# A change to a kernel

A Trainium2 kernel in raw Bass. Each change is traced through the code before it is run; then its result is given, and at the end why.

## The kernel

This version passes the check below. Parts that the changes do not touch are left out, as marked.

~~~python
import concourse.bass as bass
from concourse import mybir
from contextlib import ExitStack
FFN_ROWS = 256
def ffn_tiles(tokens, experts):
    return (2 * tokens + experts * (FFN_ROWS - 1)) // FFN_ROWS
def decoder_layer(nc, x, ctx_in, w_in, w_out, ln_g, ln_b, ln1_g, ln1_b, ln2_g, ln2_b,
                  w_q, w_kv, w_o, expert_w, w_g, b_g, rot_cos, rot_sin, batch_of, eye,
                  before, expert_ids, region_base, row_ids, tile_ids, x_rows, y_rows, out):
    F32 = mybir.dt.float32
    BF16 = mybir.dt.bfloat16
    I32 = mybir.dt.int32
# ... lines 13 to 17 left out
    P = 128
    BT = P // S
    NT = B // BT
# ... lines 21 to 30 left out
    N = B * S
    E = w_g.shape[1]
# ... lines 33 to 35 left out
    T = FFN_ROWS
    TB = T // P
    CAP = N + T
    NF = ffn_tiles(N, E)
    ROW = D + 2
    RING, W_RING, X_SLOTS = 4, 7, 8
    ZT = 4
    NZ = NT // ZT
    HALF = NT // 2
    AHEAD_TILES = 16
# ... lines 46 to 52 stand in the diff
    x_t = x.rearrange("(t b) s d -> t (b s) d", b=BT)
    ctx_t = ctx_in.rearrange("(t b) s d -> t (b s) d", b=BT)
    out_z = out.rearrange("(t b) s d -> t (b s) d", b=BT)
    ctx = ExitStack()
    with ctx:
        def sb(name, shape, dt=F32):
            return ctx.enter_context(nc.sbuf_tensor(name, shape, dt))
        def pb(name):
            return ctx.enter_context(nc.psum_tensor(name, [P, 512], F32))
        def sem(name):
            return ctx.enter_context(nc.semaphore(name))
        ident = sb("ident", [P, P])
# ... lines 65 to 67 left out
        m_half = sb("m_half", [P, ZT])
# ... lines 69 to 141 left out
        ones_row = sb("ones_row", [P, LISTS])
        eids = sb("eids", [P, E])
        rbase = sb("rbase", [P, E])
        rids = sb("rids", [P, NT, 2], I32)
# ... lines 146 to 154 left out
        den_i = sb("den_i", [P, 2, 1])
        picked = sb("picked", [P, 2, 2, E])
        mask = sb("mask", [P, 2, E], BF16)
        seen = sb("seen", [P, 2, E], BF16)
        pos_all = sb("pos_all", [P, 2, E])
        pos_sel = sb("pos_sel", [P, 2, 2, E])
        pos_f = sb("pos_f", [P, 2, 2])
        pos_i = sb("pos_i", [P, 2, 2], I32)
        routed = sb("routed", [P, 2, 2, ROW])
# ... lines 164 to 175 stand in the diff
        row_step = sb("row_step", [P, 2, LISTS])
        past = sb("past", [P, 2, LISTS])
        past_step = sb("past_step", [P, 2, LISTS])
        row_sum = sb("row_sum", [P, 2])
        list_f = sb("list_f", [P, 2])
        base_f = sb("base_f", [P, 2])
        base_i = sb("base_i", [P, 2], I32)
        list_i = sb("list_i", [P, 2], I32)
        exw_i = sb("exw_i", [P, 2], I32)
# ... lines 185 to 187 left out
        f_x = sb("f_x", [P, X_SLOTS, TB, ROW])
# ... lines 189 to 191 left out
        f_yb = wqT[:, 0:2 * TB].rearrange("p (q b) d -> p q b d", q=2)
        f_y = wvT[:].rearrange("p (q b) d -> p q b d", q=RING)
        e_y = t_flat.rearrange("p (q s c d) -> p q s c d", q=RING, s=2, c=ZT)
        e_z = [probs[:, 0], probs[:, 1], probs_n[:, 0], probs_n[:, 1]]
        e_out = value_w[:].rearrange("p (q c) d -> p q c d", c=ZT)
        e_st = sb("e_st", [P, RING, ZT, 6])
        e_mv = sb("e_mv", [P, RING, ZT, 2])
        e_ve = sb("e_ve", [P, RING, ZT])
        e_rs = sb("e_rs", [P, RING, ZT])
        e_nm = sb("e_nm", [P, RING, ZT])
        eps_ln = sb("eps_ln", [P, ZT])
        eps_l2 = sb("eps_l2", [P, ZT])
        eps_out = sb("eps_out", [P, ZT])
# ... lines 205 to 231 left out
        e_zp = [bank[:].rearrange("p (c d) -> p c d", c=ZT) for bank in (ps_s[0], ps_s[1], ps_pT, ps_a)]
        F_H = [ps_s, [ps_pT, ps_a]]
        F_Y = [ps_t[:, 0:TB * D], ps_o[:, 0:TB * D]]
# ... lines 235 to 252 left out
        prep_act = sem("prep_act")
        prep_dve = sem("prep_dve")
        x_in = [sem(f"x_in{q}") for q in range(X_RING)]
        c_in = [sem(f"c_in{q}") for q in range(X_RING)]
        names = """in_stats in_moments in_eps in_rstd x_hat_done c_hat_done xT_ps xnT_done xn_full_done xnT_lo_done qkv_ps qkv_done sq_done
        qk_eps qk_rstd rot_step kvp_done pick_done at_ps yT_done wo_ps
        neg_top_done g_lat_set kv_ps z1_done z1_stats z1_moments z1_eps z1_rstd x1_done l_hat_done
        kv_hi_done kv_lo_done kvT_ps kvT_done lT_done u_ps u_done s_ps max_done exp_done inv_done p_done pT_ps pT_hi_done pT_lo_done
        t_ps t_done o_ps z2_done z2_stats z2_moments z2_eps z2_rstd x2_done
        x2T_ps x2T_done gate_ps logits_done gexp_done top_done top_at_done den_i_done
        weight_done atf_done picked_done mask_done seen_done rows_kept rids_kept rank_ps pos_all_done pos_sel_done pos_f_done
        pos_done pad_ready tab tab_ready f_xT_ps f_xT_hi_done f_xT_lo_done f_w1_hi_done f_w1_lo_done f_h_ps f_h_done f_y_ps f_yb_done f_y_done
        e_sum_done e_stats e_moments e_eps e_rstd e_nm_done e_out_done""".split()
        (in_stats, in_moments, in_eps, in_rstd, x_hat_done, c_hat_done, xT_ps, xnT_done, xn_full_done, xnT_lo_done, qkv_ps, qkv_done, sq_done,
         qk_eps, qk_rstd, rot_step, kvp_done, pick_done, at_ps, yT_done, wo_ps,
         neg_top_done, g_lat_set, kv_ps, z1_done, z1_stats, z1_moments, z1_eps, z1_rstd, x1_done, l_hat_done,
         kv_hi_done, kv_lo_done, kvT_ps, kvT_done, lT_done, u_ps, u_done, s_ps, max_done, exp_done, inv_done,
         p_done, pT_ps, pT_hi_done, pT_lo_done, t_ps, t_done, o_ps, z2_done, z2_stats, z2_moments, z2_eps, z2_rstd,
         x2_done, x2T_ps, x2T_done, gate_ps, logits_done, gexp_done,
         top_done, top_at_done, den_i_done, weight_done, atf_done, picked_done, mask_done, seen_done, rows_kept,
         rids_kept, rank_ps, pos_all_done, pos_sel_done, pos_f_done, pos_done, pad_ready, tab,
         tab_ready, f_xT_ps, f_xT_hi_done, f_xT_lo_done, f_w1_hi_done, f_w1_lo_done, f_h_ps, f_h_done, f_y_ps, f_yb_done, f_y_done, e_sum_done, e_stats,
         e_moments, e_eps, e_rstd, e_nm_done, e_out_done) = [sem(n) for n in names]
        s_out = [sem(f"s_out{q}") for q in range(RING)]
        x_routed = [sem("x_routed0"), sem("x_routed1")]
        PAD_RING = 4
        pad_filled = [sem(f"pad_filled{q}") for q in range(PAD_RING)]
        dump_filled = sem("dump_filled")
        f_in = [sem(f"f_in{q}") for q in range(X_SLOTS)]
        fw_in = [sem(f"fw_in{q}") for q in range(W_RING)]
        y_routed = [sem(f"y_routed{q}") for q in range(RING)]
        e_in = [sem(f"e_in{q}") for q in range(RING)]
        def count(n):
            return max(n, 0) if isinstance(n, int) else n
# ... lines 287 to 318 left out
        def prep_kept(at):
            if at in DVE_JOBS:
                return prep_dve, DVE_JOBS.index(at) + 1
            return prep_act, ACT_JOBS.index(at) + 1
        block = ctx.enter_context(nc.Block())
        @block.sync
        def _(sp):
            def load(j):
                q = j % X_RING
                sp.wait_ge(z1_done, count(j - (X_RING - 1)))
                sp.wait_ge(c_hat_done, count(j - (X_RING - 1)))
                sp.dma_start(x_raw[:, q:q + 1, :], x_t[one(j), :, :].rearrange("t p d -> p t d")).then_inc(x_in[q], 16)
                sp.dma_start(c_raw[:, q:q + 1, :], ctx_t[one(j), :, :].rearrange("t p d -> p t d")).then_inc(c_in[q], 16)
            sp.dma_start(ident[:], eye).then_inc(s_ident, 16)
            load(0)
            load(1)
            sp.dma_start(wq_raw[:], w_q).then_inc(s_wq, 16)
            sp.dma_start(wkv_raw[:, 0:H * HD], w_kv[:, 0:H * HD]).then_inc(s_wk, 16)
            load(2)
            load(3)
            sp.dma_start(wkv_raw[:, H * HD:2 * H * HD], w_kv[:, H * HD:2 * H * HD]).then_inc(s_wv, 16)
            sp.dma_start(wo_raw[:], w_o.rearrange("(c p) n -> p c n", p=P)).then_inc(s_wo, 16)
            sp.dma_start(tri[:], before).then_inc(s_place, 16)
            sp.dma_start(eids[:], expert_ids).then_inc(s_place, 16)
            sp.dma_start(rbase[:], region_base).then_inc(s_place, 16)
            sp.dma_start(tids[0:NF], tile_ids.rearrange("o i -> i o")).then_inc(s_place, 16)
            sp.wait_ge(pad_ready, 2)
            pad_rows = pad_row[:].rearrange("p (o d) -> p o d", o=1).to_broadcast([P, TB, ROW])
            sp.dma_start(x_rows[E * CAP:E * CAP + T, :].rearrange("(b p) d -> p b d", p=P), pad_rows).then_inc(dump_filled, 16)
# ... lines 348 to 350 left out
            def clear(n):
                q = n % PAD_RING
                sp.wait_ge(pad_filled[q], 16 * (n // PAD_RING))
                sp.dma_start(regions[n * P:(n + 1) * P], pad_row[:].rearrange("p (o d) -> p o d", o=1).to_broadcast([P, E, ROW])
# ... lines 355 to 359 left out
            periods(sp, period)
# ... lines 361 to 364 left out
            def rows_in(i):
                k, q = part_of(i), i % X_SLOTS
                base = sp.value_load(base_i[i:i + 1, k:k + 1], min_val=0, max_val=E * CAP)
                if i >= X_SLOTS:
                    sp.wait_ge(y_routed[(i - X_SLOTS) % RING], 16 * TB * ((i - X_SLOTS) // RING + 1))
                sp.dma_start(f_x[:, q], x_rows[bass.ds(base, T), :].rearrange("(p b) d -> p b d", p=P)).then_inc(f_in[q], 16)
            def weights_in(i):
                k, q = part_of(i), i % W_RING
                e = sp.value_load(exw_i[i:i + 1, k:k + 1], min_val=0, max_val=E - 1)
                if i < 3:
                    sp.wait_ge(s_ps, UNITS * (NT - 2))
                elif i < W_RING:
                    sp.wait_ge(s_ps, UNITS * NT)
                else:
                    sp.wait_ge(f_y_ps, i - (W_RING - 1))
                    sp.wait_ge(f_yb_done, i - (W_RING - 1))
                sp.dma_start(f_w[q].rearrange("p (o f) -> p o f", o=1),
                             expert_w[bass.ds(e, 1), :, :].rearrange("e p f -> p e f")).then_inc(fw_in[q], 16)
# ... lines 383 to 391 stand in the diff
            sp.wait_ge(tab_ready, 1)
            for i in range(3):
                rows_in(i)
            for i in range(3):
                weights_in(i)
            for i in range(3, NF):
                if i == AHEAD_TILES:
                    sp.wait_ge(tab_ready, 2)
                    for s in x_routed:
                        sp.wait_ge(s, 16 * NT)
                    for q, s in enumerate(pad_filled):
                        sp.wait_ge(s, 16 * len(range(q, CAP // P, PAD_RING)))
                    sp.wait_ge(dump_filled, 16)
                rows_in(i)
                weights_in(i)
                if i in IN_AT:
                    last_in(IN_AT.index(i))
# ... lines 409 to 416 stand in the diff
                sp.wait_ge(s_out[q], 16 * (NZ // RING))
        @block.gpsimd
        def _(pool):
            nc.gpsimd.memset(m_half[:], -0.5).then_inc(half_set, 1)
            nc.gpsimd.memset(eps_ln[:], EPS_LN).then_inc(half_set, 1)
            nc.gpsimd.memset(eps_out[:], 4 * EPS_LN).then_inc(half_set, 1)
            nc.gpsimd.memset(eps_l2[:], EPS_L2).then_inc(half_set, 1)
            nc.gpsimd.memset(eps_x1[:, 0:1], EPS_LN / 4).then_inc(half_set, 1)
            nc.gpsimd.memset(eps_x1[:, 1:2], EPS_LN * EPS_LN / (4 * (1 + EPS_LN))).then_inc(half_set, 1)
            nc.gpsimd.iota(rids[:].rearrange("p (g c) s -> p g c s", c=ZT), pattern=[[2 * ZT * P, NZ], [1, ZT], [ZT, 2]],
                           base=0, channel_multiplier=2 * ZT).then_inc(half_set, 1)
# ... lines 428 to 436 left out
            def scale(t, k):
                n, sl = t * 4 + k, k % 2
                pool.wait_ge(inv_done, n + 1)
                pool.wait_ge(pT_ps, count(n - 1))
# ... lines 441 to 467 left out
            def x_low(j):
# ... lines 469 to 471 left out
                nc.gpsimd.tensor_tensor(xnT_lo[:, q], xn_full[:, q], xnT_hi[:, q].bitcast(F32), ALU.subtract).then_inc(xnT_lo_done, 1)
            def ctx_hat(j):
                q = j % 2
                pool.wait_ge(in_rstd, j + 1)
                pool.wait_ge(kvT_ps, count(j - 1))
                nc.gpsimd.tensor_scalar(c_hat[:, q], c_raw[:, j % X_RING], mv_in[:, q, 1, 0:1], rs_in[:, q, 1:2],
                                        ALU.subtract, ALU.mult).then_inc(c_hat_done, 1)
            def latent_hat(j):
                q = j % 2
                pool.wait_ge(z1_rstd, j + 1)
                nc.gpsimd.tensor_scalar(l_hat[:, q], z1[:, q], mv_z1[:, q, 0:1], rs_z1[:, q, 1:2],
                                        ALU.subtract, ALU.mult).then_inc(l_hat_done, 1)
# ... lines 484 to 536 left out
            def result_out(i):
                q = i % RING
                pool.wait_ge(f_y_done, TB * (i + 1))
                for b in range(TB):
                    settle(pool)
                    pool.indirect_dma_start(
                        out=y_rows, out_offset=bass.IndirectOffsetOnAxis(ap=f_x[:, i % X_SLOTS, b, D + 1:D + 2].bitcast(U32), axis=0),
                        in_=f_y[:, q, b], in_offset=None, bounds_check=2 * N - 1, oob_is_err=False).then_inc(y_routed[q], 16)
            def sum_rows(g):
                q = g % RING
                pool.wait_ge(e_in[q], 16 * (g // RING + 1))
                pool.wait_ge(e_out_done, count(ZT * g - ZT * (RING - 1)))
                nc.gpsimd.tensor_tensor(e_z[q], e_y[:, q, 0], e_y[:, q, 1], ALU.add).then_inc(e_sum_done, 1)
            def out_rstds(g):
                q = g % RING
                rstd(e_mv[:, q, :, 1], e_ve[:, q], e_rs[:, q], eps_out, e_moments, ZT * (g + 1), e_eps, e_rstd, g)
            z2_rstds(NT - 2)
# ... lines 554 to 560 stand in the diff
                    z2_rstds(NT - 1)
                if i == 1:
                    for sl in range(2):
                        route(NT - 3, (NT - 3) % 2, sl)
                if i == 5:
                    for j in range(NT - 2, NT):
                        for sl in range(2):
# ... lines 568 to 575 stand in the diff
        def _(act):
            act.dma_start(win_raw[:], w_in.rearrange("(c p) d -> p c d", p=P)).then_inc(s_win, 16)
            act.dma_start(wout_raw[:], w_out).then_inc(s_win, 16)
            act.dma_start(gcol[:], ln_g.rearrange("(p o) -> p o", o=1)).then_inc(s_norm, 16)
            act.dma_start(bcol[:], ln_b.rearrange("(p o) -> p o", o=1)).then_inc(s_norm, 16)
            act.dma_start(cosb[:], rot_cos).then_inc(s_rot, 16)
            act.dma_start(sinb[:], rot_sin).then_inc(s_rot, 16)
            act.dma_start(member[:], batch_of).then_inc(s_rot, 16)
            def keep_prepared(at):
# ... lines 585 to 619 left out
            def keep_rows(j):
                act.wait_ge(kv_ps, j + 1)
                act.wait_ge(t_ps, count(4 * (j - 3)))
# ... lines 623 to 629 left out
            def exps(t, k):
                n, sl = t * 4 + k, k % 2
                act.wait_ge(max_done, n + 1)
                act.wait_ge(p_done, count(n - 1))
# ... lines 634 to 637 left out
            def round_pT(t, k):
                m, ss = t * 4 + (k - 1), (k - 1) % 2
                act.wait_ge(pT_ps, m + 1)
                act.wait_ge(t_ps, count(m - 1))
# ... lines 642 to 658 left out
            def upper_weights(i):
                act.wait_ge(fw_in[i % W_RING], 16 * (i // W_RING + 1))
                act.wait_ge(f_h_ps, count((i - 1) * (FC // 2)))
                nc.scalar.activation(f_w1_hi[:, i % 2], f_w[i % W_RING][:, 0:F], ACT.Copy).then_inc(f_w1_hi_done, 1)
            def upper_rows(i):
                act.wait_ge(f_xT_ps, i + 1)
                act.wait_ge(f_h_ps, count((i - 1) * (FC // 2)))
                nc.scalar.activation(f_xT_hi[:, i % 2], F_XT, ACT.Copy).then_inc(f_xT_hi_done, 1)
# ... lines 667 to 732 left out
            def gelus(i):
                act.wait_ge(fw_in[i % W_RING], 16 * (i // W_RING + 1))
                for c in range(FC):
                    act.wait_ge(f_h_ps, i * (FC // 2) + (c // 2 + 1))
                    if c == 0:
                        act.wait_ge(f_y_ps, count(i - 1))
                    nc.scalar.activation(f_h[:, i % 2, c], F_H[i % 2][c // 2][:, (c % 2) * T:(c % 2 + 1) * T], ACT.Gelu,
                                         bias=f_w[i % W_RING][:, B1_AT + c:B1_AT + c + 1]).then_inc(f_h_done, 1)
            def norm_out(g):
                q = g % RING
                z = e_z[q] if g < HALF_GROUPS else e_zp[q]
                act.wait_ge(e_nm_done, g + 1)
                act.wait_ge(s_out[q], 16 * (g // RING))
                for c in range(ZT):
                    nc.scalar.activation(e_out[:, q, c], z[:, c], ACT.Identity, scale=e_rs[:, q, c:c + 1],
                                         bias=e_nm[:, q, c:c + 1]).then_inc(e_out_done, 1)
            def store_out(g):
                q = g % RING
                act.wait_ge(e_out_done, ZT * g + ZT)
                settle(act)
                act.dma_start(out_z[bass.ds(g * ZT, ZT), :, :].rearrange("t p d -> p t d"), e_out[:, q]).then_inc(s_out[q], 16)
            keep_t(NT, 0, NT % 2)
            round_pT(NT, 0)
# ... lines 756 to 762 stand in the diff
                if i < NF:
                    gelus(i)
                if i == 0:
                    keep_x2T(NT - 2)
                if i == 3:
                    keep_x2T(NT - 1)
# ... lines 769 to 778 stand in the diff
        @block.vector
        def _(dve):
            nc.vector.memset(pad_row[:, 0:D + 1], 0.0).then_inc(pad_ready, 1)
            nc.vector.memset(pad_row[:, D + 1:D + 2].bitcast(I32), 2 * N).then_inc(pad_ready, 1)
            nc.vector.memset(ones[:], 1.0).then_inc(pad_ready, 1)
            nc.vector.memset(ones_row[:], 1.0).then_inc(pad_ready, 1)
            nc.vector.memset(list_at[:, 0], 0.0).then_inc(pad_ready, 1)
            nc.vector.memset(list_row[:, 1, LISTS:LISTS + 1], float(E * CAP)).then_inc(pad_ready, 1)
            nc.vector.memset(seen[:, 0], 0.0).then_inc(seen_done, 1)
            def keep_prepared(at):
                kind, g, dst = jobs[at]
                bank = job_bank(at)
                if kind == "m":
                    dve.wait_ge(prep_act, ACT_JOBS.index(at) + 1)
                    nc.vector.scalar_tensor_tensor(heads_of(g, score_lo[:]), bank[:].rearrange("p (c d) -> p c d", c=4), QS_SCALE,
                                                   heads_of(g, score_hi[:]).bitcast(F32), ALU.mult, ALU.subtract).then_inc(prep_dve, 1)
# ... lines 795 to 811 left out
            def in_hats(j):
                dve.wait_ge(in_rstd, j + 1)
                nc.vector.tensor_scalar(x_hat[:, j % 2], x_raw[:, j % X_RING], mv_in[:, j % 2, 0, 0:1], rs_in[:, j % 2, 0:1],
                                        ALU.subtract, ALU.mult).then_inc(x_hat_done, 1)
# ... lines 816 to 860 left out
            def x1_norm(j):
                dve.wait_ge(z1_rstd, j + 1)
                nc.vector.tensor_scalar(rows[:, j % ROWS_RING], z1[:, j % 2], mv_z1[:, j % 2, 0:1], rs_z1[:, j % 2, 0:1],
                                        ALU.subtract, ALU.mult).then_inc(x1_done, 1)
            def rows_low(j):
                dve.wait_ge(kv_hi_done, j + 1)
                nc.vector.tensor_tensor(kv_lo[:, j % KV_RING], KV_BACK.rearrange("p (b d) -> p b d", b=BT),
                                        kv_hi[:, j % KV_RING].bitcast(F32), ALU.subtract).then_inc(kv_lo_done, 1)
            def split_latents(j):
# ... lines 870 to 872 left out
                nc.vector.tensor_tensor(lT_lo[:, pair, l].rearrange("p (b s) -> p b s", s=S), kvT[:, c3, 0:4:2],
                                        lT_hi[:, pair, l].bitcast(F32).rearrange("p (b s) -> p b s", s=S),
                                        ALU.subtract).then_inc(lT_done, 1)
            steps = [0]
            def then(ins):
                steps[0] += 1
                ins.then_inc(tab, 1)
                dve.wait_ge(tab, steps[0])
            def keep_counts(n):
                then(nc.vector.tensor_copy(cnt_f[:, n, 0], B_COUNT))
                then(nc.vector.tensor_scalar(cnt_f[:, n, 1], B_COUNT, float(T - 1), None, ALU.add))
            def count_tiles(n):
                then(nc.vector.tensor_copy(cnt_i[:, n], cnt_f[:, n]))
                then(nc.vector.tensor_scalar(nt_i[:, n], cnt_i[:, n], T.bit_length() - 1, None, ALU.arith_shift_right))
                then(nc.vector.tensor_copy(nt_f[:, n], nt_i[:, n]))
            def half_lists():
# ... lines 889 to 894 stand in the diff
                at = list_at[:, 0:lists].rearrange("p l e -> p (l e)")
                then(nc.vector.tensor_tensor_scan(list_end[:, n, 0:m], ones_row[:, 0:m], length, 0.0, ALU.mult, ALU.add))
                then(nc.vector.tensor_tensor(list_off[:, n, 0:m], at, list_end[:, n, 0:m], ALU.subtract))
                then(nc.vector.tensor_tensor(list_off[:, n, 0:m], list_off[:, n, 0:m], length, ALU.add))
                then(nc.vector.scalar_tensor_tensor(list_row[:, n, 0:m].rearrange("p (l e) -> p l e", e=E),
                                                    list_off[:, n, 0:m].rearrange("p (l e) -> p l e", e=E), float(T),
                                                    rbase[:].rearrange("p (o e) -> p o e", o=1).to_broadcast([P, lists, E]),
                                                    ALU.mult, ALU.add))
            def tile_rows(n, m):
                then(nc.vector.tensor_tensor(row_step[:, n, 0:m], list_row[:, n, 1:m + 1], list_row[:, n, 0:m], ALU.subtract))
                then(nc.vector.tensor_scalar(past[0:NF, n, 0:m], list_end[0:NF, n, 0:m], tids[0:NF, 0:1], None, ALU.is_le))
                then(nc.vector.tensor_tensor(past_step[0:NF, n, 0:m], past[0:NF, n, 0:m], row_step[0:NF, n, 0:m], ALU.mult))
                then(nc.vector.tensor_reduce(row_sum[0:NF, n:n + 1], past_step[0:NF, n, 0:m], axis=AX.X, op=ALU.add))
                then(nc.vector.tensor_reduce(list_f[0:NF, n:n + 1], past[0:NF, n, 0:m], axis=AX.X, op=ALU.add))
            def tile_table(n):
                then(nc.vector.tensor_scalar(base_f[0:NF, n:n + 1], row_sum[0:NF, n:n + 1], tid_rows[0:NF, 0:1], float(E * CAP),
                                             ALU.add, ALU.min))
                then(nc.vector.tensor_copy(base_i[0:NF, n:n + 1], base_f[0:NF, n:n + 1]))
                then(nc.vector.tensor_copy(list_i[0:NF, n:n + 1], list_f[0:NF, n:n + 1]))
                nc.vector.tensor_scalar(exw_i[0:NF, n:n + 1], list_i[0:NF, n:n + 1], E - 1, None,
                                        ALU.bitwise_and).then_inc(tab_ready, 1)
            def rest_rows(i):
                dve.wait_ge(f_xT_hi_done, i + 1)
                if i < 2:
                    dve.wait_ge(u_ps, UNITS * NT)
                dve.wait_ge(f_h_ps, count((i - 1) * (FC // 2)))
                nc.vector.tensor_tensor(f_xT_lo[:, i % 2], F_XT, f_xT_hi[:, i % 2].bitcast(F32), ALU.subtract).then_inc(f_xT_lo_done, 1)
            def rest_weights(i):
                dve.wait_ge(f_w1_hi_done, i + 1)
                dve.wait_ge(f_h_ps, count((i - 1) * (FC // 2)))
                nc.vector.tensor_tensor(f_w1_lo[:, i % 2], f_w[i % W_RING][:, 0:F], f_w1_hi[:, i % 2].bitcast(F32),
                                        ALU.subtract).then_inc(f_w1_lo_done, 1)
            def period(t, c, part=None):
                p = c % 2
                p3, p2, p1 = (p + 3) % 2, p, (p + 1) % 2
                def row_max(k):
                    n, sl = t * 4 + k, k % 2
                    dve.wait_ge(s_ps, n + 1)
                    dve.wait_ge(exp_done, count(n - 1))
# ... lines 934 to 939 left out
                def keep_pT(k):
                    m, ss = t * 4 + (k - 1), (k - 1) % 2
                    dve.wait_ge(pT_hi_done, m + 1)
                    nc.vector.tensor_tensor(pT_lo[:, ss], ps_pT[:], pT_hi[:, ss].bitcast(F32), ALU.subtract).then_inc(pT_lo_done, 1)
# ... lines 944 to 955 left out
                def x2_norm():
                    dve.wait_ge(z2_rstd, t - 1)
                    nc.vector.tensor_scalar(rows[:, (t - 2) % ROWS_RING], z2[:, p], mv_z2[:, p, 0:1], rs_z2[:, p, 0:1],
                                            ALU.subtract, ALU.mult).then_inc(x2_done, 1)
# ... lines 960 to 991 left out
                def route_rows():
                    dve.wait_ge(x_routed[p], (t - (p + 4)) * 16)
                    dve.wait_ge(den_i_done, t - 3)
                    nc.vector.tensor_scalar(routed[:, p, :, D], gexp[:, p], den_i[:, p, 0:1], 2.0,
                                            ALU.mult, ALU.mult).then_inc(weight_done, 1)
                    dve.wait_ge(x2_done, t - 3)
                    settle(dve)
                    nc.vector.tensor_copy(routed[:, p, :, 0:D],
                                          rows[:, one((t - 4) % ROWS_RING), :].to_broadcast([P, 2, D])).then_inc(rows_kept, 1)
                    nc.vector.tensor_copy(routed[:, p, :, D + 1:D + 2].bitcast(I32).rearrange("p s o -> p o s"),
# ... lines 1002 to 1009 stand in the diff
                    nc.vector.tensor_tensor(pos_sel[:, p], picked[:, p], pos_all[:, p:p + 1].to_broadcast([P, 2, E]),
                                            ALU.mult).then_inc(pos_sel_done, 1)
                def place_sum():
                    dve.wait_ge(pos_sel_done, t - 3)
                    nc.vector.tensor_reduce(pos_f[:, p], pos_sel[:, p], axis=AX.X, op=ALU.add).then_inc(pos_f_done, 1)
                def place_int():
                    dve.wait_ge(pos_f_done, t - 3)
                    dve.wait_ge(x_routed[p], (t - (p + 4)) * 16)
# ... lines 1018 to 1136 left out
                if on(t, -3):
                    gate_mask()
                if on(t, -4):
                    place_int()
                if t == NT - 1:
                    rest_rows(0)
                if unit_on(t, 2):
                    keep_pT(3)
                if t == NT - 1:
# ... lines 1146 to 1153 stand in the diff
                    list_rows(0, 1)
                if t == HALF + 7:
                    tile_rows(0, E - 1)
                if t == HALF + 8:
                    tile_table(0)
            def stats(j):
                dve.wait_ge(c_hat_done, count(j - 1))
                in_sums(j)
                in_mean(j, 0)
# ... lines 1163 to 1181 left out
            nc.vector.tensor_tensor(winT_lo[:], banks[0][:, 0:3 * D], winT_hi[:].bitcast(F32), ALU.subtract).then_inc(win_kept, 1)
# ... lines 1183 to 1227 left out
            nc.vector.tensor_scalar(tid_rows[0:NF], tids[0:NF], float(T), None, ALU.mult).then_inc(pad_ready, 1)
# ... lines 1229 to 1234 left out
            def result(i):
                q = i % RING
                dve.wait_ge(f_y_ps, i + 1)
                dve.wait_ge(f_y_done, count(TB * i - TB))
                nc.vector.tensor_tensor(f_yb[:, i % 2], F_Y[i % 2].rearrange("p (b d) -> p b d", d=D),
                                        f_w[i % W_RING][:, B2_AT:B2_AT + D].rearrange("p (o d) -> p o d", o=1).to_broadcast([P, TB, D]),
                                        ALU.add).then_inc(f_yb_done, 1)
                dve.wait_ge(y_routed[q], 16 * TB * (i // RING))
                dve.wait_ge(f_yb_done, i + 1)
                for b in range(TB):
                    nc.vector.scalar_tensor_tensor(f_y[:, q, b], f_yb[:, i % 2, b], f_x[:, i % X_SLOTS, b, D:D + 1],
                                                   f_x[:, i % X_SLOTS, b, 0:D], ALU.mult, ALU.add).then_inc(f_y_done, 1)
            def ffn(i):
                if i + 1 < NF:
                    rest_rows(i + 1)
                    rest_weights(i + 1)
                if i:
                    result(i - 1)
            def out_stats(g):
                q = g % RING
                z = e_z[q] if g < HALF_GROUPS else e_zp[q]
                dve.wait_ge(e_sum_done, g + 1)
                for c in range(ZT):
                    nc.vector.bn_stats(e_st[:, q, c], z[:, c]).then_inc(e_stats, 1)
                for c in range(ZT):
                    dve.wait_ge(e_stats, g * ZT + (c + 1))
                    settle(dve)
                    nc.vector.bn_aggr(e_mv[:, q, c], e_st[:, q, c]).then_inc(e_moments, 1)
            def out_shift(g):
                q = g % RING
                dve.wait_ge(e_rstd, g + 1)
                nc.vector.scalar_tensor_tensor(e_nm[:, q], e_mv[:, q, :, 0], -1.0, e_rs[:, q], ALU.mult, ALU.mult).then_inc(e_nm_done, 1)
            period(NT, 0, "z2")
            period(NT, 0, "gate")
# ... lines 1269 to 1289 left out
            ffn(5)
            period(NT + 2, 2, "seen")
            period(NT + 2, 2, "place")
            ffn(6)
            period(NT + 3, 3, "seen")
            period(NT + 3, 3, "place")
            period(NT + 1, 1, "inverse")
            period(NT + 2, 2, "inverse")
            period(NT + 2, 2, "rows")
# ... lines 1299 to 1321 stand in the diff
                    out_shift(g - 1)
            out_shift(NZ - 1)
        @block.tensor
        def _(pe):
            pe.wait_ge(s_ident, 16)
            pe.wait_ge(s_win, 32)
            def prepare(at):
                kind, what, _ = jobs[at]
                bank = job_bank(at)
# ... lines 1331 to 1350 left out
                for c in range(4):
                    o = bank[:, c * P:(c + 1) * P]
                    if kind in ("in", "t"):
                        last = nc.tensor.transpose(o, what[c], ident[:])
# ... lines 1355 to 1362 left out
            def score(t, k, c):
# ... lines 1364 to 1368 left out
                pe.wait_ge(exp_done, count(n - 1))
# ... lines 1370 to 1389 left out
            def turn_probs(t, k):
# ... lines 1391 to 1393 left out
                for j in range(UP):
                    last = nc.tensor.transpose(ps_pT[:, j * P:(j + 1) * P], probs_n[:, ss, j], ident[:])
# ... lines 1396 to 1407 left out
            def latents_part(n):
                pair = n // 8 % 2
                if n % 4 == 0:
                    tiles = min(n // 4 + 2, NT) if n >= 8 else 2
                    pe.wait_ge(lT_done, tiles)
                    pe.wait_ge(kvT_done, 3 * tiles)
                pe.wait_ge(u_done, n if n >= 8 else count(n - 1))
# ... lines 1415 to 1423 left out
            def turn_x(j):
                pe.wait_ge(x_hat_done, j + 1)
                pe.wait_ge(z1_done, count(j if j >= FILL else j - 1))
                nc.tensor.transpose(A_XT(j), x_hat[:, j % 2], ident[:]).then_inc(xT_ps, 1)
# ... lines 1428 to 1433 left out
            def turn_queries(j):
                pe.wait_ge(kvp_done, j + 1)
                pe.wait_ge(pick_done, j + 1)
                nc.tensor.transpose(A_QT(j), qkv[:, j % 2, 0:D], ident[:])
# ... lines 1438 to 1441 left out
            def turn_latents(j):
# ... lines 1443 to 1445 left out
                nc.tensor.transpose(KVT(j)[:, 0:P], l_hat[:, j % 2], ident[:])
                last = nc.tensor.transpose(KVT(j)[:, P:2 * P], c_hat[:, j % 2], ident[:])
                last.then_inc(kvT_ps, 1)
            def turn_rows_back(j):
                pe.wait_ge(kv_lo_done, min(j, 2))
                for b in range(BT):
                    last = nc.tensor.transpose(KV_BACK[:, b * D:(b + 1) * D],
                                               kvT[:, j % 4, 2 * b:2 * b + 2].rearrange("p n s -> p (n s)"), ident[:])
                last.then_inc(kv_ps, 1)
            def gate(t):
                pe.wait_ge(x2T_done, t - 2)
                nc.tensor.matmul(B_GATE, x2T[:, (t - 3) % 2], wg_sb[:], start=True, stop=True).then_inc(gate_ps, 1)
            def rank(t):
                q = t % 2
                pe.wait_ge(mask_done, t - 3)
                pe.wait_ge(seen_done, t - 3)
# ... lines 1462 to 1468 stand in the diff
            def turn_x2(t):
                pe.wait_ge(x2_done, t - 1)
                pe.wait_ge(pos_all_done, count(t - 3))
                pe.wait_ge(kv_lo_done, min(t + 3, NT))
                nc.tensor.transpose(B_XT, rows[:, (t - 2) % ROWS_RING], ident[:]).then_inc(x2T_ps, 1)
            def rowsT(i):
                pe.wait_ge(f_in[i % X_SLOTS], 16 * (i // X_SLOTS + 1))
                if i == 0:
                    pe.wait_ge(u_done, UNITS * NT)
                pe.wait_ge(f_xT_lo_done, i)
                for b in range(TB):
                    last = nc.tensor.transpose(F_XT[:, b * P:(b + 1) * P], f_x[:, i % X_SLOTS, b, 0:D], ident[:])
                last.then_inc(f_xT_ps, 1)
            def period(t, c):
                p = c % 2
                for k in range(UNITS):
# ... lines 1485 to 1515 left out
                    if k == 1 and on(t, 2):
                        pe.wait_ge(logits_done, count(t - 2))
# ... lines 1518 to 1581 left out
            def hidden(i):
                pe.wait_ge(fw_in[i % W_RING], 16 * (i // W_RING + 1))
                pe.wait_ge(f_xT_hi_done, i + 1)
                pe.wait_ge(f_xT_lo_done, i + 1)
                pe.wait_ge(f_w1_hi_done, i + 1)
                pe.wait_ge(f_w1_lo_done, i + 1)
# ... lines 1588 to 1591 left out
                pe.wait_ge(f_h_done, count(i * FC - FC))
                for c in range(FC):
# ... lines 1594 to 1598 left out
                    if c % 2:
                        done.then_inc(f_h_ps, 1)
            def result(i):
                pe.wait_ge(f_h_done, i * FC + FC)
                if i == 1:
                    pe.wait_ge(z2_done, NT)
                pe.wait_ge(f_yb_done, count(i - 1))
                for b in range(TB):
# ... lines 1607 to 1609 left out
                last.then_inc(f_y_ps, 1)
            def ffn(i):
                if i + 1 < NF:
                    rowsT(i + 1)
                hidden(i)
                if i:
                    result(i - 1)
            def sum_rows(g):
                q = g % RING
                pe.wait_ge(e_in[q], 16 * (g // RING + 1))
                pe.wait_ge(f_h_done, NF * FC)
                pe.wait_ge(e_out_done, count(ZT * g - ZT * (RING - 1)))
                z = e_zp[q].rearrange("p c d -> p (c d)")
                nc.tensor.matmul(z, ident[:], e_y[:, q, 0].rearrange("p c d -> p (c d)"), start=True, stop=False)
                nc.tensor.matmul(z, ident[:], e_y[:, q, 1].rearrange("p c d -> p (c d)"), start=False, stop=True).then_inc(e_sum_done, 1)
            weigh(NT, 0, 0)
            gate(NT)
            turn_probs(NT, 0)
            out_part(NT, 1, 0)
            weigh(NT, 1, 0)
            rank(NT)
            ffn(0)
            out_part(NT, 2, 0)
            out_part(NT, 3, 0)
            turn_x2(NT)
            ffn(1)
            gate(NT + 1)
# ... lines 1637 to 1650 left out
            for i in range(8, NF):
                ffn(i)
            result(NF - 1)
            for g in range(HALF_GROUPS, NZ):
# ... lines 1655 to 1661 left out
def shape_constants(batches, length, width, experts):
# ... lines 1663 to 1671 left out
    return {
# ... lines 1673 to 1681 left out
        "tile_ids": np.arange(ffn_tiles(tokens, experts), dtype=f32)[None],
# ... lines 1683 to 1716 left out
~~~

## The check

Each version is built for the chip and then run in the instruction-level simulator with its race detector on. The run must end, and the outputs must be finite and agree with the reference within bounds. A version can fail by a data race, a semaphore race, a deadlock, NaN or inf, wrong values, a read of memory that it has not written, or a refusal by the build. The simulator fills memory that was never written with NaN and refuses most reads of bytes that still belong to an earlier tile. The race detector takes semaphore waits and drains, with what follows from them, as order. Queue order serves between TensorE's matmuls and transposes, except in the row-tile case below; on another engine it does not order a compute instruction's write after an earlier compute instruction's read, whatever the distance. It also counts as data races, when nothing orders them, two engines on one PSUM bank and 32-partition quadrant, reads included; two matmuls from different row tiles of one tiling mode into one bank and quadrant; and two Pool instructions in which different Q7 cores both read or both write the same 16 partitions, the cores being counted from each operand's start partition. A wait on an engine's compute instruction covers its earlier compute instructions. Most reads of SBUF or PSUM bytes last written under another tensor's name are refused, padding included.

## Change 1, to the kernel above

~~~diff
--- before.py
+++ after.py
@@ -46,7 +46,11 @@
     assert 2 * HALF * P >= AHEAD_TILES * T + E * (T - 1)
     HALF_TILES = ffn_tiles(HALF * P, E)
     HALF_GROUPS = HALF // ZT
-    LISTS = 3 * E
+    MOST = 3 * NT // 4
+    MOST_TILES = ffn_tiles(MOST * P, E)
+    MOST_GROUPS = MOST // ZT
+    KEPT = [HALF, MOST]
+    LISTS = 4 * E
     IN_AT = [HALF_TILES + X_SLOTS + 7 * g // 2 for g in range(HALF_GROUPS)]
     SUM_AT = [i - 4 for i in IN_AT]
     QS_SCALE = 1.0 / HD ** 0.5
@@ -164,12 +168,12 @@
         pad_row = sb("pad_row", [P, ROW])
         ROWS_RING = 10
         rows = sb("rows", [P, ROWS_RING, D])
-        cnt_f = sb("cnt_f", [P, 2, 2, E])
-        cnt_i = sb("cnt_i", [P, 2, 2, E], I32)
-        nt_i = sb("nt_i", [P, 2, 2, E], I32)
-        nt_f = sb("nt_f", [P, 2, 2, E])
-        list_len = sb("list_len", [P, 3, E])
-        list_at = sb("list_at", [P, 3, E])
+        cnt_f = sb("cnt_f", [P, 3, 2, E])
+        cnt_i = sb("cnt_i", [P, 3, 2, E], I32)
+        nt_i = sb("nt_i", [P, 3, 2, E], I32)
+        nt_f = sb("nt_f", [P, 3, 2, E])
+        list_len = sb("list_len", [P, 4, E])
+        list_at = sb("list_at", [P, 4, E])
         list_end = sb("list_end", [P, 2, LISTS])
         list_off = sb("list_off", [P, 2, LISTS])
         list_row = sb("list_row", [P, 2, LISTS + 1])
@@ -383,9 +387,10 @@
             def last_in(g):
                 q = g % RING
                 sp.wait_ge(e_sum_done, count(g - (RING - 1)))
-                if g == 0:
+                if g in (0, HALF_GROUPS, MOST_GROUPS):
+                    tiles = {0: HALF_TILES, HALF_GROUPS: MOST_TILES, MOST_GROUPS: NF}[g]
                     for n, s in enumerate(y_routed):
-                        sp.wait_ge(s, 16 * TB * len(range(n, HALF_TILES, RING)))
+                        sp.wait_ge(s, 16 * TB * len(range(n, tiles, RING)))
                 sp.dma_start(e_y[:, q].rearrange("p s c d -> p (s c) d"),
                              y_rows[bass.ds(g * (2 * ZT * P), 2 * ZT * P), :].rearrange("(p r) d -> p r d", p=P)
                              ).then_inc(e_in[q], 16)
@@ -409,8 +414,6 @@
             for g in range(HALF_GROUPS):
                 if IN_AT[g] >= NF:
                     last_in(g)
-            for n, s in enumerate(y_routed):
-                sp.wait_ge(s, 16 * TB * len(range(n, NF, RING)))
             for g in range(HALF_GROUPS, NZ):
                 last_in(g)
             for q in range(RING):
@@ -554,7 +557,7 @@
             route(NT - 5, (NT - 5) % 2, 1)
             for sl in range(2):
                 route(NT - 4, NT % 2, sl)
-            for i in range(NF + 4):
+            for i in range(NF + 5):
                 if i < NF:
                     result_out(i)
                 if i == 0:
@@ -568,8 +571,8 @@
                             route(j, j % 2, sl)
                 if i in SUM_AT:
                     sum_rows(SUM_AT.index(i))
-                if i - 1 in SUM_AT:
-                    out_rstds(SUM_AT.index(i - 1))
+                if i - 2 in SUM_AT:
+                    out_rstds(SUM_AT.index(i - 2))
             for g in range(HALF_GROUPS, NZ):
                 out_rstds(g)
         @block.scalar
@@ -756,7 +759,7 @@
             gate_exps(NT - 3)
             keep_t(NT, 1, NT % 2)
             nc.scalar.activation(sq_junk[:, 0, 0:1], eps_ln[:, 0:1], ACT.Gelu)
-            for i in range(NF + 6):
+            for i in range(NF + 7):
                 if i + 1 < NF:
                     upper_rows(i + 1)
                     upper_weights(i + 1)
@@ -769,10 +772,10 @@
                 if i == 5:
                     gate_exps(NT - 2)
                     gate_exps(NT - 1)
-                if i - 4 in SUM_AT:
-                    norm_out(SUM_AT.index(i - 4))
                 if i - 5 in SUM_AT:
-                    store_out(SUM_AT.index(i - 5))
+                    norm_out(SUM_AT.index(i - 5))
+                if i - 6 in SUM_AT:
+                    store_out(SUM_AT.index(i - 6))
             for g in range(HALF_GROUPS, NZ):
                 norm_out(g)
                 store_out(g)
@@ -889,6 +892,9 @@
                 then(nc.vector.tensor_copy(list_len[:, 0], nt_f[:, 0, 0]))
                 then(nc.vector.tensor_tensor(list_len[:, 1], nt_f[:, 0, 1], nt_f[:, 0, 0], ALU.subtract))
                 then(nc.vector.tensor_copy(list_at[:, 1:3], nt_f[:, 0]))
+            def most_lists():
+                then(nc.vector.tensor_tensor(list_len[:, 2], nt_f[:, 1, 1], nt_f[:, 0, 1], ALU.subtract))
+                then(nc.vector.tensor_copy(list_at[:, 3], nt_f[:, 1, 1]))
             def list_rows(n, lists):
                 m = lists * E
                 length = list_len[:, 0:lists].rearrange("p l e -> p (l e)")
@@ -1002,8 +1008,8 @@
                                           rids[:, one(t - 4), :]).then_inc(rids_kept, 1)
                 def place_all():
                     dve.wait_ge(rank_ps, t - 3)
-                    if t == HALF + 4:
-                        keep_counts(0)
+                    if t - 4 in KEPT:
+                        keep_counts(KEPT.index(t - 4))
                     nc.vector.tensor_tensor(pos_all[:, p], B_RANK, rbase[:], ALU.add).then_inc(pos_all_done, 1)
                 def place_picked():
                     dve.wait_ge(pos_all_done, t - 3)
@@ -1146,8 +1152,10 @@
                     rest_weights(0)
                 if on(t, 5):
                     scale_queries(t + 5)
-                if t == HALF + 4:
-                    count_tiles(0)
+                if t - 4 in KEPT:
+                    count_tiles(KEPT.index(t - 4))
+                if t == MOST + 5:
+                    most_lists()
                 if t == HALF + 5:
                     half_lists()
                 if t == HALF + 6:
@@ -1299,23 +1307,23 @@
             period(NT + 3, 3, "rows")
             ffn(7)
             dve.wait_ge(rank_ps, NT + 1)
-            keep_counts(1)
-            count_tiles(1)
-            then(nc.vector.tensor_tensor(list_len[:, 2], nt_f[:, 1, 1], nt_f[:, 0, 1], ALU.subtract))
+            keep_counts(2)
+            count_tiles(2)
+            then(nc.vector.tensor_tensor(list_len[:, 3], nt_f[:, 2, 1], nt_f[:, 1, 1], ALU.subtract))
             ffn(8)
-            list_rows(1, 3)
+            list_rows(1, 4)
             ffn(9)
             tile_rows(1, LISTS)
             tile_table(1)
-            for i in range(10, NF + 5):
+            for i in range(10, NF + 6):
                 if i < NF:
                     ffn(i)
                 if i == NF:
                     result(NF - 1)
-                if i - 2 in SUM_AT:
-                    out_stats(SUM_AT.index(i - 2))
                 if i - 3 in SUM_AT:
-                    out_shift(SUM_AT.index(i - 3))
+                    out_stats(SUM_AT.index(i - 3))
+                if i - 4 in SUM_AT:
+                    out_shift(SUM_AT.index(i - 4))
             for g in range(HALF_GROUPS, NZ):
                 out_stats(g)
                 if g > HALF_GROUPS:
@@ -1462,7 +1470,7 @@
                 pe.wait_ge(logits_done, min(t - 2, NT))
                 pe.wait_ge(pos_all_done, t - 4)
                 pe.wait_ge(kv_lo_done, min(t + 3, NT))
-                if t == HALF + 4:
+                if t - 4 in KEPT:
                     nc.tensor.matmul(B_COUNT, ones[:], seen[:, q], start=True, stop=True)
                 nc.tensor.matmul(B_RANK, ones[:], seen[:, q], start=True, stop=False)
                 nc.tensor.matmul(B_RANK, tri_bf[:], mask[:, q], start=False, stop=True).then_inc(rank_ps, 1)
~~~

### Trace

1. The diff, hunk by hunk.
- Constants: `MOST`, `MOST_TILES`, `MOST_GROUPS`, `KEPT`; `LISTS` goes from 3E to 4E.
- SBUF: `cnt_*` and `nt_*` get three snapshots, `list_len` and `list_at` four lists.
- SP `last_in`: `y_routed` waits at three groups (0, `HALF_GROUPS`, `MOST_GROUPS`). The block waiting for all NF tiles before the second-half loads is removed.
- Pool: `out_rstds` one trip later. ACT: `norm_out` and `store_out` one trip later. DVE: `out_stats` and `out_shift` one trip later.
- DVE: `most_lists`, `keep_counts`/`count_tiles` at two periods; final snapshot index 2; `list_rows(1, 4)`.
- PE `rank`: `B_COUNT` matmul at two periods.

2. Sizes. NT and E are not printed. The assert `2 * HALF * P >= AHEAD_TILES * T + E * (T - 1)` with E = 8 needs NT*128 >= 6136, so NT = 32 (4096) is out and NT = 64 (8192) fits. With NT = 64, E = 8: N = 8192, NF = 18424//256 = 71, HALF = 32, HALF_TILES = 39, MOST = 48, MOST_TILES = 14328//256 = 55, HALF_GROUPS = 8, MOST_GROUPS = 12, NZ = 16. `IN_AT` = 47, 50, 54, 57, 61, 64, 68, 71. `SUM_AT` = 43, 46, 50, 53, 57, 60, 64, 67. The last `IN_AT` equals NF, which is what the printed branch `if IN_AT[g] >= NF` serves. NF - HALF_TILES is 32 for any E of 8 or 16, so the relations hold there too.

3. Does the count snapshot at MOST hold the right thing? `rank(52)` runs `nc.tensor.matmul(B_COUNT, ones[:], seen[:, q]...)` before the `B_RANK` pair; t-4 = 48, so `seen` covers tiles 0..47, as t = 36 does for 0..31. The start flag of the count clears bits before the rank group opens, so no open group is lost. DVE waits `rank_ps >= t - 3`, then `keep_counts(1)` finishes through `tab` before `pos_all_done`. The next rank waits `pos_all_done, t - 4`. That closes the bank conflict on this pair. Is t a Python number there? `min(t - 2, NT)` and `min(t + 3, NT)` in the same function point to it; the loop helper is left out.

4. Are the lists written before they are read? `count_tiles(1)` at t = 52 writes `nt_f[:, 1]`; `most_lists` at t = 53 reads `nt_f[:, 1, 1]` and `nt_f[:, 0, 1]` (written at t = 36). `list_at[:, 0]` is the memset, 1:3 comes from `half_lists`, 3 from `most_lists`. `list_len` 0, 1, 2 and then 3 are written before `list_rows(1, 4)`. Each goes through `then`, which waits on `tab`, so same-engine reads are ordered. m = 32 = `LISTS`; `list_row[:, 1, 32]` has its memset; `ones_row`, `row_step` and `past` are LISTS wide. Closed.

5. Are the tile orders right? Lists run floor(half), the partial tiles to ceil(half), then ceil(half)..ceil(most), then ceil(most)..ceil(all). The prefix through list 2 has at most 55 tiles and completes every row of tokens below MOST. `exw_i` masks the list number with E-1, still the expert. Groups 8..11 after 55 tiles, 12..15 after 71: values agree.

6. Growth in SBUF is E-sized: three extra-list buffers of a few hundred bytes. Skipped.

7. Shifted loops. Pool: `out_rstds(7)` at i = 69 < 76. DVE: `out_stats(7)` at i = 70, `out_shift(7)` at 71 < 77. ACT: `norm_out(7)` at 72, `store_out(7)` at 73 < 78. All reached. Deadlock? DVE at 70 needs the Pool sum at 67, which needs `f_y_done` of tile 67 (DVE trip 68). Closed.

8. `y_routed` thresholds. A tile's increments follow the completion of the tile four before it, since DVE waits `y_routed[q], 16 * TB * (i // RING)` before `f_y`. So the wait for 55 tiles is met only by the right ones.

9. What else hung on the removed block? `e_sum_done` is incremented by two engines: Pool for groups 0..7 (the eighth at Pool trip 67) and PE for groups 8..15. Formerly SP waited for `y_routed` of all 71 tiles before `last_in(8)`. Pool issued `result_out(69..70)` after `out_rstds(7)`, which waited for the `e_moments` of `out_stats(7)`, itself behind `e_sum_done >= 8`, so `e_in[0]` = 48 came after Pool's eighth increment, and PE's ninth followed it.

10. After the change `last_in(8)` waits `e_sum_done >= 5` and `y_routed` for 55 tiles only. Is PE's `sum_rows(8)` still ordered after Pool's `sum_rows(7)`? Its waits are `e_in[0] >= 48`, `f_h_done >= 71*FC`, `e_out_done >= 20` (group 4), and in queue before it `result(70)` with `f_yb_done >= 69`.
- `f_yb_done` 69 is DVE `result(68)` in DVE trip 69. Its predecessor `result(67)` waited `y_routed[3]` for tile 63. Pool known to 63.
- `f_h_done` of tile 70 is ACT trip 70, after `norm_out(6)` in trip 69. That needs `e_nm_done` 7, from `out_shift(6)` in DVE trip 68, which needs `e_rstd` 7, from Pool `out_rstds(6)` in trip 66. Pool known to 66.
- `out_stats(7)`, the consumer of the eighth sum, is in DVE trip 70, after `rest_rows(70)` (trip 69) and after the `f_yb` that PE needs. `norm_out(7)` is ACT trip 72, after the last gelu.
Pool's sum 7 is in trip 67, one trip past everything proven. `last_in(7)`, issued just before `last_in(8)`, fills `e_in[3]`, which PE's group 8 does not await.

11. Consequence. With seven Pool sums done, the increment to 8 can come from Pool's group 7 or PE's group 8. DVE `out_stats(7)` waits `e_sum_done >= 8`, and SP `last_in(11)` waits `e_sum_done >= 8` before it overwrites `e_y` slot 3, which Pool's sum 7 reads. Either wait can be met by the wrong increment. The lines left out in `hidden` could hold another wait on Pool, but none printed does.

12. Would the old spacing have closed it? With `out_stats` at i-2, `out_stats(7)` stood in trip 69 after `ffn(69)`, hence after `rest_rows(70)` and the `f_yb` of 68 too; it would not have. The removed NF wait was the only tie.

13. Remaining places: PE's `e_zp[0]` write into `ps_s[0]` has `f_h_done, NF * FC`. DRAM reads of groups 8..11 beside later scatters touch rows of other tokens, as groups 0..7 did. `e_y` slots 0..2 are covered by e_sum 5, 6, 7, which are Pool's own.

14. Weighing. Tables, counts and values hold. The one open fault is the unordered pair of increments from Pool and PE on `e_sum_done`, a fault of order whatever the timing; the data race on `e_y` slot 3 follows from it. The forecast is a semaphore race, with the inferred NT and the left-out lines as the doubt.

Verdict before the run: it fails with a semaphore race (chance of passing: 20 in 100).

### Result

The version failed with a semaphore race.

~~~text
SemaphoreRace: PE (I-34407) increments semaphore 212:e_sum_done from 8 to 9 and is not ordered after SP (I-2677)'s wait for it >= 8, which can be met by Pool (I-6829) (incremented it to 8) and also by this update: on hardware the wait may pass after either.
~~~

## Trying a fix

Steps 10 and 11 found this fault: PE (I-34407) is `sum_rows(8)`, Pool (I-6829) is the sum of group 7, and SP (I-2677) is the wait in `last_in(11)`. PE must wait for all `HALF_GROUPS` Pool increments before adding its own, which serves every waiter.

~~~diff
--- before.py
+++ after.py
@@ -1627,4 +1627,5 @@
                 pe.wait_ge(e_in[q], 16 * (g // RING + 1))
                 pe.wait_ge(f_h_done, NF * FC)
+                pe.wait_ge(e_sum_done, HALF_GROUPS)
                 pe.wait_ge(e_out_done, count(ZT * g - ZT * (RING - 1)))
                 z = e_zp[q].rearrange("p c d -> p (c d)")
~~~

Only Pool can bring `e_sum_done` to 8, so PE's increment to 9 now follows all eight Pool sums, and the waits for 8 in `last_in(11)` and `out_stats(7)` mean group 7. No cycle arises: Pool's sum needs `e_in[3]` from `last_in(7)`, which SP issues before anything that needs PE's sums. The remaining risk is a fault hidden behind this one, in the earlier `y_rows` loads or the values. Chance of passing: 88 in 100.

The patched version passed the check.

The pass confirms that no reported fault was hidden behind the first in the simulator; the patched version was not run on a chip. The wait cures the fault and keeps the earlier second-half loads. It gives up a possible overlap between PE's `sum_rows(8)` and Pool's `sum_rows(7)`. For later groups the same wait is already met.

## Why change 1 failed

The rule is the message's: a counting wait that either of two unordered updates can meet is a race. Before the change, SP's wait for all NF tiles ahead of `last_in(HALF_GROUPS)` kept PE behind Pool's last sum.

A chip is exposed too: SP could load `e_y` slot 3 before Pool reads it. The Trainium skill's architecture page says engines synchronise only through semaphores. How often that would occur is not run.

The trace in hindsight. The forecast was right, and steps 9 to 11 decided it: the removed wait, Pool proven only to trip 66, and `last_in(11)` waiting for 8.

Step 14 calls the left-out lines a doubt; the result settles that none of them orders the pair. Step 2 infers NT = 64 from an assert, with E = 8 assumed; the message bears out `HALF_GROUPS` = 8, not E. Steps 3 and 10 rest partly on left-out lines, the loop helper and the middle of `hidden`.

Step 12, that the old spacing would not have closed it, recounts correctly but is not run. Step 6 is false in its count: not three buffers grow but six in the diff (`cnt_f`, `cnt_i`, `nt_i`, `nt_f`, `list_len`, `list_at`) and seven more through `LISTS`. At its E = 8 they add 736 bytes per partition in all, and nothing in the verdict hung on it. The patched version passed with those buffers as they stand.

To carry over. When a change removes or splits a wait ahead of a phase in which a second engine takes over incrementing a semaphore, check, for each wait on that semaphore, that every increment of the second engine which the wait does not count is still ordered after the wait or after the increments that it counts. If one is ordered after neither, one cure is to make the second engine wait for the first engine's last count before its own first increment, and another is to give each engine its own semaphore.
